# A change to a kernel

A Trainium2 kernel in raw Bass. Each change is traced through the code before it is run; then its result is given, and at the end why.

## The inputs

From the reference program:

~~~python
kernel_name = 'mk_adaln_ffn_d2_seqx_r4_6e4a70'
~~~

The reference program's inputs, by name, type and shape:

~~~text
x: float32 [64, 64, 256]
cond_512: float32 [64, 128]
L0_cond_weight: float32 [256, 256]
L0_cond_bias: float32 [256]
L0_cond_affine_w: float32 [256, 128]
L0_cond_affine_b: float32 [256]
L0_ffn_w1: float32 [1024, 256]
L0_ffn_conv_w: float32 [1024, 1, 3]
L0_ffn_conv_b: float32 [1024]
L0_ffn_w2: float32 [256, 1024]
L1_cond_W_dec: float32 [128, 7710]
L1_cond_b_dec: float32 [7710]
L1_cond_V: float32 [30, 256]
L1_ffn_W_fc: float32 [1024, 256]
L1_ffn_ln_w: float32 [1024]
L1_ffn_ln_b: float32 [1024]
L1_ffn_W_proj: float32 [256, 1024]
~~~

## The kernel

This version passes the check below. Parts that the changes do not touch are left out, as marked.

~~~python
from contextlib import ExitStack
import concourse.bass as bass
from concourse import mybir
F32 = mybir.dt.float32
F32R = mybir.dt.float32r
BF16 = mybir.dt.bfloat16
ALU = mybir.AluOpType
ACT = mybir.ActivationFunctionType
AX_X = mybir.AxisListType.X
P = 128
ROUND = 12582912.0
def adaln_ffn_program(
    nc: bass.Bass,
    x: bass.AP,
    x_t: bass.AP,
    cond_t: bass.AP,
    style_w: bass.AP,
    style_b: bass.AP,
    mod_w: bass.AP,
    mod_bias: bass.AP,
    w1_t: bass.AP,
    conv_w: bass.AP,
# ... lines 23 to 34 left out
):
    TOKENS, C = x.shape
    BATCHES = cond_t.shape[1]
    SEQ = TOKENS // BATCHES
    HID = w1_t.shape[2]
    RANK = dec_b.shape[2]
    CK = C // P
    HC = HID // P
    GT = 512
    GROUPS = TOKENS // GT
    GB = GT // SEQ
    TT = GT // P
    KP = 32
    WN = HID * C
    UNITS = CK * KP // 8
    GAIN = float(P) ** -0.5
    POOL_MUL = 4
    DVE_MUL = HC - POOL_MUL
    FIRST_LOOP = 2
    LAST_LOOP = GROUPS - 2
    with ExitStack() as ctx:
        def sb(name, shape, dt=F32):
            return ctx.enter_context(nc.sbuf_tensor(name, shape, dt))
        def pb(name, shape):
            return ctx.enter_context(nc.psum_tensor(name, shape, F32))
        def sem(name):
            return ctx.enter_context(nc.semaphore(name))
# ... lines 62 to 86 left out
        ones = sb("ones", [P, P])
        minus_half = sb("minus_half", [P, 1])
        unused = sb("unused", [P, 1])
        wsum = sb("wsum", [P, 4])
        wstat = sb("wstat", [P, 4, 4])
        xt_in = sb("xt_in", [P, 2, CK, GT])
# ... lines 93 to 117 left out
        raw = {
            "w1": hid[:, 0:4, :].rearrange("p a b -> p (a b)"),
            "w2": hid[:, 4:8, :].rearrange("p a b -> p (a b)"),
            "fc": gelu[:, 1, 0:4, :].rearrange("p a b -> p (a b)"),
            "proj": gelu[:, 1, 4:8, :].rearrange("p a b -> p (a b)"),
        }
        hbank = [pb(f"hbank{n}", [P, GT]) for n in range(4)]
        gbank = [pb(f"gbank{n}", [P, GT]) for n in range(2)]
        pbank = [pb(f"pbank{n}", [P, GT]) for n in range(2)]
        ld_style = sem("ld_style")
        ld_mod = sem("ld_mod")
        ld_w = {n: sem("ld_" + n) for n in raw}
# ... lines 130 to 132 left out
        ld_xt = [sem(f"ld_xt{n}") for n in range(2)]
# ... lines 134 to 141 left out
        wscale_step = sem("wscale_step")
# ... lines 143 to 147 left out
        u_copied = sem("u_copied")
# ... lines 149 to 189 left out
        z_split = sem("z_split")
        f_psum = sem("f_psum")
        gelu_done = sem("gelu_done")
        square_done = sem("square_done")
        square_used = sem("square_used")
        proj_psum = sem("proj_psum")
        ln_step = sem("ln_step")
        rstd_ready = sem("rstd_ready")
        def wait_past(eng, s, n):
            if not isinstance(n, int) or n > 0:
                eng.wait_ge(s, n)
        def unit_bank(unit):
            return hbank[unit - 2] if 2 <= unit < 6 else pbank[unit % 2]
        def num(g):
            j, s = g
            return s if isinstance(j, int) and j == 0 else 2 * j + s
        def half_of(g):
            j, s = g
            return s // 2 if isinstance(j, int) and j == 0 else j + s // 2
        def schedule(eng, step):
            for i in range(-1, FIRST_LOOP):
                step(0, i)
            with eng.Fori(FIRST_LOOP // 2, LAST_LOOP // 2) as j:
                step(j, 0)
                step(j, 1)
            for i in range(LAST_LOOP, GROUPS + 2):
                step(0, i)
        def stages(j, s):
            def at(d):
                if isinstance(j, int) and not 0 <= s + d < GROUPS:
                    return None
                return (j, s + d)
            return at(2), at(1), at(0), at(-1), at(-2)
        block = ctx.enter_context(nc.Block())
        @block.sync
        def _(sp):
            for h in range(2):
                sp.dma_start(cond_s[:, h * BATCHES:(h + 1) * BATCHES], cond_t).then_inc(ld_style, 16)
            sp.dma_start(stylew_s, style_w).then_inc(ld_style, 16)
            sp.dma_start(styleb_s[:, :], style_b).then_inc(ld_style, 16)
            sp.dma_start(modw_s[:, :, :], mod_w).then_inc(ld_mod, 16)
            sp.dma_start(bias_s[:, :], mod_bias.to_broadcast([P, C])).then_inc(ld_mod, 16)
            sp.dma_start(xt_in[:, 0, :, :], x_t[:, :, 0:GT]).then_inc(ld_xt[0], 16)
            sp.dma_start(raw["w1"], w1_t.rearrange("p a b -> p (a b)")).then_inc(ld_w["w1"], 16)
            sp.dma_start(raw["w2"], w2_t.rearrange("p a b -> p (a b)")).then_inc(ld_w["w2"], 16)
            sp.dma_start(convw_s[:, :, :], conv_w).then_inc(ld_conv, 16)
            sp.dma_start(convb_s[:, :], conv_b).then_inc(ld_conv, 16)
            sp.dma_start(xt_in[:, 1, :, :], x_t[:, :, GT:2 * GT]).then_inc(ld_xt[1], 16)
            sp.dma_start(raw["fc"], fc_t.rearrange("p a b -> p (a b)")).then_inc(ld_w["fc"], 16)
            sp.dma_start(raw["proj"], proj_t.rearrange("p a b -> p (a b)")).then_inc(ld_w["proj"], 16)
            sp.dma_start(decw_s, dec_w).then_inc(ld_dec, 16)
            sp.dma_start(decb_s[:, :, :], dec_b).then_inc(ld_dec, 16)
            sp.dma_start(declw_s, dec_last_w).then_inc(ld_dec, 16)
            sp.dma_start(declb_s, dec_last_b.to_broadcast([P, P])).then_inc(ld_dec, 16)
            sp.dma_start(v_s, v_t).then_inc(ld_ln, 16)
            sp.dma_start(lnw_s[:, :], ln_w).then_inc(ld_ln, 16)
            sp.dma_start(lnb_s[:, :], ln_b).then_inc(ld_ln, 16)
            def load_xt(g):
                n, p = num(g), g[1] % 2
                sp.wait_ge(xm_ready, CK * (n - 1))
                sp.dma_start(xt_in[:, p, :, :], x_t[:, :, bass.ds(n * GT, GT)]).then_inc(ld_xt[p], 16)
            def store(g):
                n = num(g)
                sp.wait_ge(pbank_free, 2 + TT * n + TT)
                sp.dma_start(out[bass.ds(n * GT, GT), :].rearrange("(t p) c -> p t c", p=P),
                             xs[:, bass.ds(n * TT * C, TT * C)].rearrange("p (t c) -> p t c", t=TT))\
                  .then_inc(stored, 16)
            load_xt((0, 2))
            load_xt((0, 3))
            sp.wait_ge(u_ready, 8)
            for g in range(GROUPS):
                sp.dma_start(xs_t[:, g, :].rearrange("p (t c) -> p t c", t=TT),
                             x[g * GT:(g + 1) * GT, :].rearrange("(t p) c -> p t c", p=P)).then_inc(ld_x, 16)
            with sp.Fori(0, GROUPS // 2 - 2) as j:
# ... lines 264 to 266 left out
            with sp.Fori(GROUPS // 2 - 2, GROUPS // 2) as j:
                for s in range(2):
                    store((j, s))
            sp.wait_ge(stored, 16 * GROUPS)
        @block.gpsimd
        def _(pool):
            nc.gpsimd.memset(ident[:, :], 0.0).then_inc(consts_ready, 1)
            nc.gpsimd.memset(ones[:, :], 1.0).then_inc(consts_ready, 1)
            nc.gpsimd.memset(minus_half[:, :], -0.5).then_inc(consts_ready, 1)
            nc.gpsimd.memset(square[:, :, 0:1], 0.0).then_inc(square_used, 4)
# ... lines 277 to 282 left out
            def modulate(g):
                n = num(g)
                pool.wait_ge(ld_xt[g[1] % 2], 16 * (half_of(g) + 1))
                pool.wait_ge(setup_dve, 2)
                wait_past(pool, y_psum, 2 * n)
                for k in range(CK):
                    nc.gpsimd.tensor_tensor(
                        xm[:, k, :].rearrange("p (b t) -> p b t", b=GB),
                        xt_in[:, g[1] % 2, k, :].rearrange("p (b t) -> p b t", b=GB),
                        style[:, k, bass.ds(n * GB, GB)].unsqueeze(2).broadcast_to([P, GB, SEQ]),
                        ALU.mult).then_inc(xm_ready, 1)
                pool.wait_ge(setup_dve, 5)
                nc.gpsimd.tensor_copy(
                    sel[:, :].rearrange("p (b t) -> p b t", b=GB),
                    ident2[:, bass.ds(n * GB, GB)].bitcast(F32).unsqueeze(2).broadcast_to([P, GB, SEQ])).then_inc(sel_ready, 1)
            def ternary(n, name, to, done):
                w = raw[name]
                pool.wait_ge(wscale_step, 5 + 4 * n + 3)
                nc.gpsimd.tensor_scalar(w, w, wstat[:, n, 2:3], ROUND, ALU.mult, ALU.add).then_inc(done, 1)
                pool.wait_ge(done, 1)
                nc.gpsimd.tensor_scalar(w, w, -ROUND, 1.0, ALU.add, ALU.mult).then_inc(done, 1)
                pool.wait_ge(done, 2)
                nc.gpsimd.tensor_scalar(to, w, 1.0, -1.0, ALU.min, ALU.max).then_inc(done, 1)
            def scaled_proj():
# ... lines 307 to 310 left out
                for c in range(HC):
                    nc.gpsimd.tensor_scalar(wst[:, c, 0:C], w[:, c * C:(c + 1) * C], lnw_s[:, c:c + 1], 0.0,
                                            ALU.mult, ALU.add).then_inc(proj_quant, 1)
            def inverse_root(g, t):
                pool.wait_ge(ln_step, 3 * (TT * num(g) + t) + 3)
                nc.gpsimd.tensor_tensor(rstd[:, t:t + 1], ln_stat[:, t, 4:5], minus_half[:, :], ALU.pow)\
                  .then_inc(rstd_ready, 1)
            def add_squares(g, chunks):
                n = num(g)
                total = square_sum[:, g[1] % 2, :]
                for c in chunks:
                    pool.wait_ge(square_done, HC * n + c + 1)
                    if c == 1:
                        nc.gpsimd.tensor_tensor(total, square[:, 0, :], square[:, 1, :], ALU.add)\
                          .then_inc(square_used, 2)
                    else:
                        pool.wait_ge(square_used, 4 + HC * n + c)
                        nc.gpsimd.tensor_tensor(total, total, square[:, c % 4, :], ALU.add)\
                          .then_inc(square_used, 1)
            def keep_x1(g):
                n = num(g)
                pool.wait_ge(l1_tables, 2)
                for t in range(TT):
                    pool.wait_ge(x1_ready, TT * n + t + 1)
                    nc.gpsimd.tensor_tensor(xs[:, bass.ds(n * TT * C + t * C, C)], x1[:, t, :], lnb_proj[:, :],
                                            ALU.add).then_inc(x1_kept, 1)
            def scale_hidden(g):
                n = num(g)
                pool.wait_ge(scale_ready, n + 1)
                for c in range(DVE_MUL, HC):
                    nc.gpsimd.tensor_tensor(hid[:, c, :], hid[:, c, :], scale_b[:, :], ALU.mult).then_inc(mul_pool, 1)
            def step(j, s):
                a2, a, b, d, e = stages(j, s)
                if e is not None:
                    add_squares(e, range(1, 5))
                if isinstance(j, int) and s == 0:
                    ternary(2, "fc", raw["fc"], fc_quant)
                    scaled_proj()
                if a2 is not None:
                    modulate(a2)
                if e is not None:
                    add_squares(e, range(5, HC))
                if d is not None:
                    keep_x1(d)
                if e is not None:
                    inverse_root(e, 0)
                    inverse_root(e, 1)
                if b is not None:
                    scale_hidden(b)
                if e is not None:
                    inverse_root(e, 2)
                    inverse_root(e, 3)
            modulate((0, 0))
            ternary(1, "w2", w2q[:, :, :].rearrange("p a b -> p (a b)"), w2_quant)
            schedule(pool, step)
        @block.scalar
        def _(act):
            act.wait_ge(consts_ready, 7)
            act.wait_ge(setup_dve, 4)
            nc.scalar.activation(demod_b[:, 0, 0:C], demod_b[:, 1, 0:C], ACT.Sqrt).then_inc(setup_act, 1)
            def weight_sum(n, name):
                act.wait_ge(ld_w[name], 16)
                nc.scalar.activation(hq[:, 0:4, :].rearrange("p a b -> p (a b)"), raw[name], ACT.Abs,
                                     accum_out=wsum[:, n:n + 1]).then_inc(wsum_ready, 1)
                act.wait_ge(wsum_ready, n + 1)
            def centre_tap(n, c):
                act.wait_ge(h_psum, HC * n + c + 1)
                wait_past(act, hq_ready, HC // 2 * n)
                act.wait_ge(ld_conv, 32)
                nc.scalar.activation(hid[:, c, :], hbank[c % 4][:, :], ACT.Identity, bias=convb_s[:, c:c + 1],
                                     scale=convw_s[:, c, 1:2]).then_inc(tap1_done, 1)
            def silu(n, c):
                act.wait_ge(conv_done, HC * n + c + 1)
                nc.scalar.activation(hid[:, c, :], hid[:, c, :], ACT.Silu).then_inc(silu_done, 1)
            def take_demod(g, u):
                n = num(g)
                act.wait_ge(demod_psum, 2 * n + u + 1)
                wait_past(act, y_scaled, 2 * n)
                if isinstance(n, int) and n == 0:
                    act.wait_ge(setup_dve, 12)
                nc.scalar.activation(demod_b[:, u, :], gbank[0][:, :], ACT.Copy).then_inc(demod_ready, 1)
            def gelu_chunk(g, c):
                n, p = num(g), g[1] % 2
                act.wait_ge(f_psum, HC * n + c + 1)
                if c == 0:
                    act.wait_ge(l1_tables, 2)
                nc.scalar.activation(gelu[:, p, c, :], hbank[c % 4][:, :], ACT.Gelu).then_inc(gelu_done, 1)
            def square_chunk(g, c):
                n, p = num(g), g[1] % 2
                act.wait_ge(gelu_done, HC * n + c + 1)
                act.wait_ge(square_used, HC * n + c + 1)
                nc.scalar.activation(square[:, c % 4, :], gelu[:, p, c, :], ACT.Square).then_inc(square_done, 1)
            def take_x1t(g):
                n = num(g)
                for k in range(CK):
                    act.wait_ge(x1t_psum, 2 * n + k + 1)
                    wait_past(act, z_psum, n)
# ... lines 408 to 413 left out
            def take_u(g):
                n = num(g)
                act.wait_ge(u_copied, UNITS)
                wait_past(act, z_psum, n)
                for k in range(CK):
# ... lines 419 to 433 left out
            def load_table(function):
                nc.scalar.activation(unused[:, :], minus_half[:, :], function)
# ... lines 436 to 477 left out
        def _(dve):
            dve.wait_ge(setup_pe, 1)
            for k in range(CK):
                nc.vector.tensor_scalar(style[:, k, :], hbank[0][:, k * BATCHES:(k + 1) * BATCHES], GAIN,
                                        styleb_s[:, k:k + 1], ALU.mult, ALU.add).then_inc(setup_dve, 1)
            style_sq = u_g[:, :, 0:2, :, :].rearrange("p k b q r -> p k (b q r)")[:, :, 0:2 * BATCHES]
            mod_sq = x1_t[:, :, 0:C]
            dve.wait_ge(ld_mod, 32)
            nc.vector.tensor_tensor(mod_sq, modw_s[:, :, :], modw_s[:, :, :], ALU.mult).then_inc(wscale_step, 1)
            dve.wait_ge(setup_dve, 2)
            nc.vector.tensor_tensor(style_sq[:, :, 0:BATCHES], style[:, :, :], style[:, :, :], ALU.mult)\
              .then_inc(wscale_step, 1)
            nc.vector.tensor_tensor(style_sq[:, :, BATCHES:2 * BATCHES], style[:, :, :], style[:, :, :], ALU.mult)\
              .then_inc(setup_dve, 1)
            dve.wait_ge(setup_pe, 2)
            ssum, root, t1, t2 = demod_b[:, 1, 0:C], demod_b[:, 0, 0:C], demod_b[:, 1, C:2 * C], demod_b[:, 0, C:2 * C]
            nc.vector.tensor_scalar(ssum, hbank[1][:, 0:C], 1e-8, None, ALU.add).then_inc(setup_dve, 1)
            dve.wait_ge(consts_ready, 7)
            nc.vector.tensor_tensor(ident2[:, :], ident[:, 0:BATCHES], ident[:, BATCHES:2 * BATCHES], ALU.add)\
# ... lines 497 to 499 left out
            dve.wait_ge(setup_dve, 6)
            nc.vector.tensor_tensor(t1, t1, ssum, ALU.mult).then_inc(setup_dve, 1)
            dve.wait_ge(setup_dve, 7)
            nc.vector.tensor_tensor(t1, t1, root, ALU.add).then_inc(setup_dve, 1)
            dve.wait_ge(setup_dve, 8)
            nc.vector.tensor_scalar(t1, t1, 0.5, None, ALU.mult).then_inc(setup_dve, 1)
            dve.wait_ge(setup_dve, 9)
            nc.vector.reciprocal(t2, t1).then_inc(setup_dve, 1)
            nc.vector.tensor_tensor(root, t1, bias_s[:, :], ALU.mult).then_inc(setup_dve, 1)
            dve.wait_ge(setup_dve, 11)
            nc.vector.tensor_copy(demod_parts[:, :], t2).then_inc(wscale_step, 1)
            nc.vector.tensor_copy(bias_parts[:, :], root).then_inc(wscale_step, 1)
            dve.wait_ge(wscale_step, 4)
            nc.vector.tensor_tensor(demod_parts[64:128, :], demod_b[64:128, 0, C:2 * C],
                                    demod_parts[64:128, :].bitcast(F32), ALU.subtract).then_inc(wscale_step, 1)
            nc.vector.tensor_tensor(bias_parts[64:128, :], demod_b[64:128, 0, 0:C],
                                    bias_parts[64:128, :].bitcast(F32), ALU.subtract).then_inc(setup_dve, 1)
            dve.wait_ge(wscale_step, 5)
            def weight_scale(n):
                done = 5 + 4 * n
                dve.wait_ge(wtotal_ready, n + 1)
                nc.vector.tensor_scalar(wstat[:, n, 0:1], pbank[n % 2][:, 0:1], 1.0 / WN, None, ALU.mult)\
                  .then_inc(wscale_step, 1)
                dve.wait_ge(wscale_step, done + 1)
                if n < 2:
                    nc.vector.tensor_scalar(wstat[:, n, 1:2], wstat[:, n, 0:1], 1e-5, None, ALU.max)\
                      .then_inc(wscale_step, 1)
                else:
                    nc.vector.tensor_scalar(wstat[:, n, 1:2], wstat[:, n, 0:1], 1e-6, None, ALU.add)\
                      .then_inc(wscale_step, 1)
                dve.wait_ge(wscale_step, done + 2)
                nc.vector.reciprocal(wstat[:, n, 2:3], wstat[:, n, 1:2]).then_inc(wscale_step, 1)
                dve.wait_ge(wscale_step, done + 3)
                nc.vector.reciprocal(wstat[:, n, 3:4], wstat[:, n, 2:3]).then_inc(wscale_step, 1)
                dve.wait_ge(wscale_step, done + 4)
            def ternary_w1():
                w = raw["w1"]
                nc.vector.tensor_scalar(w, w, wstat[:, 0, 2:3], ROUND, ALU.mult, ALU.add).then_inc(w1_quant, 1)
                dve.wait_ge(w1_quant, 1)
                nc.vector.tensor_scalar(w, w, -ROUND, 1.0, ALU.add, ALU.min).then_inc(w1_quant, 1)
                dve.wait_ge(w1_quant, 2)
                nc.vector.tensor_scalar(w1q[:, :, :].rearrange("p a b -> p (a b)"), w, -1.0, None, ALU.max)\
                  .then_inc(w1_quant, 1)
            def decoder_unit(unit):
                k, r = divmod(unit, KP // 8)
                r *= 8
                m = min(8, RANK - r)
                dve.wait_ge(ld_dec, 64)
                dve.wait_ge(u_ready, unit + 1)
                nc.vector.tensor_tensor(
                    u_all[:, k, :, r:r + m].rearrange("p b r -> p r b"),
                    unit_bank(unit)[:, 0:m * BATCHES].rearrange("p (r b) -> p r b", r=m),
                    decb_s[:, k, r:r + m].unsqueeze(2).broadcast_to([P, m, BATCHES]),
                    ALU.add).then_inc(u_copied, 1)
            def decoder_last():
                dve.wait_ge(u_ready, UNITS + 1)
                nc.vector.tensor_tensor(u_last, pbank[0][:, 0:P], declb_s, ALU.add).then_inc(u_last_step, 1)
                dve.wait_ge(u_last_step, 1)
                nc.vector.tensor_copy(u_last_parts[:, :], u_last).then_inc(u_last_step, 1)
                dve.wait_ge(u_last_step, 2)
                nc.vector.tensor_tensor(u_last_parts[64:128, :], u_last[64:128, :],
                                        u_last_parts[64:128, :].bitcast(F32), ALU.subtract)\
                  .then_inc(u_last_step, 1)
            def combined_weight():
                for m in range(2):
                    cols = slice(m * GT, (m + 1) * GT)
                    dve.wait_ge(g_ready, m + 1)
                    nc.vector.tensor_copy(g_parts[:, cols], pbank[m][:, :]).then_inc(g_step, 1)
                    dve.wait_ge(g_step, 3 * m + 1)
                    for q in (1, 3):
                        rows = slice(q * KP, q * KP + KP)
                        nc.vector.tensor_tensor(g_parts[rows, cols], pbank[m][rows, :],
                                                g_parts[rows, cols].bitcast(F32), ALU.subtract)\
                          .then_inc(g_step, 1)
            def norm_tables():
                dve.wait_ge(lnsum_ready, 1)
                nc.vector.tensor_scalar(wst_mean[:, :], pbank[0][:, 0:C], -1.0 / HID, None, ALU.mult)\
                  .then_inc(l1_tables, 1)
                nc.vector.tensor_copy(lnb_proj[:, :], pbank[0][:, C:2 * C]).then_inc(l1_tables, 1)
                dve.wait_ge(l1_tables, 1)
                nc.vector.tensor_tensor(wst[:, :, 0:C], wst[:, :, 0:C],
                                        wst_mean[:, :].unsqueeze(1).broadcast_to([P, HC, C]), ALU.add)\
                  .then_inc(pbank_free, 2)
            def demodulate(g, u):
                n = num(g)
                dve.wait_ge(y_psum, 2 * n + u + 1)
                dve.wait_ge(demod_ready, 2 * n + u + 1)
                wait_past(dve, xqt_psum, 2 * n)
                nc.vector.tensor_tensor(y[:, 2 * u:2 * u + 2, :].rearrange("p t c -> p (t c)"), gbank[1][:, :],
                                        demod_b[:, u, :], ALU.mult).then_inc(y_scaled, 1)
            def clip(g):
                n = num(g)
                dve.wait_ge(y_scaled, 2 * n + 2)
                nc.vector.tensor_scalar(y[:, :, :], y[:, :, :], 256.0, -256.0, ALU.min, ALU.max)\
                  .then_inc(y_clipped, 1)
                dve.wait_ge(y_clipped, n + 1)
                nc.vector.tensor_reduce(y_stat[:, 0, :], y[:, :, :], AX_X, ALU.max,
                                        apply_absolute_value=True).then_inc(y_maxed, 1)
            def quantise(g):
                n = num(g)
                dve.wait_ge(y_maxed, n + 1)
                nc.vector.tensor_scalar(y_stat[:, 1, :], y_stat[:, 0, :], 1e-5, None, ALU.max).then_inc(y_scale, 1)
                dve.wait_ge(y_scale, 5 * n + 1)
                nc.vector.reciprocal(y_stat[:, 2, :], y_stat[:, 1, :]).then_inc(y_scale, 1)
                dve.wait_ge(y_scale, 5 * n + 2)
                nc.vector.tensor_scalar(y_stat[:, 3, :], y_stat[:, 2, :], 127.0, None, ALU.mult).then_inc(y_scale, 1)
                dve.wait_ge(y_scale, 5 * n + 3)
                nc.vector.reciprocal(y_stat[:, 4, :], y_stat[:, 3, :]).then_inc(y_scale, 1)
                for t in range(TT):
                    nc.vector.tensor_scalar(y[:, t, :], y[:, t, :], y_stat[:, 3, t:t + 1], ROUND, ALU.mult,
                                            ALU.add).then_inc(y_rounded, 1)
                    if t == 0:
                        dve.wait_ge(y_scale, 5 * n + 4)
                        nc.vector.tensor_scalar(y_back[:, :], y_stat[:, 4, :], wstat[:, 0, 3:4], None, ALU.mult)\
                          .then_inc(y_scale, 1)
                dve.wait_ge(y_scale, 5 * n + 5)
                for t in range(TT):
                    dve.wait_ge(y_rounded, TT * n + t + 1)
                    nc.vector.tensor_scalar(y[:, t, :], y[:, t, :], -ROUND, y_back[:, t:t + 1], ALU.add,
                                            ALU.mult).then_inc(xq_ready, 1)
            def low_part(g, k):
                n = num(g)
                dve.wait_ge(xq_hi_ready, 2 * n + k + 1)
                wait_past(dve, h_psum, HC * n)
                nc.vector.tensor_tensor(xq_lo[:, k, :], gbank[k][:, :], xq_hi[:, k, :].bitcast(F32),
                                        ALU.subtract).then_inc(xq_lo_ready, 1)
            def tap0(n, c):
# ... lines 627 to 629 left out
                nc.vector.scalar_tensor_tensor(out=o[:, :, 1:SEQ], in0=h[:, :, 0:SEQ - 1], scalar=convw_s[:, c, 0:1],
                                               in1=o[:, :, 1:SEQ], op0=ALU.mult, op1=ALU.add).then_inc(tap0_done, 1)
            def tap2(n, c):
                dve.wait_ge(tap0_done, HC * n + c + 1)
# ... lines 634 to 638 left out
            def hidden_max(g, u):
                n = num(g)
                dve.wait_ge(silu_done, HC * n + HC)
                wait_past(dve, max_t_psum, n)
                half = slice(u * GT // 2, (u + 1) * GT // 2)
                nc.vector.tensor_reduce(hid_max[:, half], hid[:, :, half].rearrange("p c t -> p t c"), AX_X, ALU.max,
                                        apply_absolute_value=True).then_inc(hid_maxed, 1)
            def hidden_scale(g):
                n = num(g)
                dve.wait_ge(max_t_psum, n + 1)
                wait_past(dve, scale_psum, n)
                nc.vector.tensor_reduce(h_stat[:, 0, :], gbank[0][:, :].rearrange("p (t q) -> p t q", t=TT), AX_X,
                                        ALU.max).then_inc(h_scale, 1)
                dve.wait_ge(h_scale, 6 * n + 1)
                nc.vector.tensor_scalar(h_stat[:, 1, :], h_stat[:, 0, :], 1e-5, None, ALU.max).then_inc(h_scale, 1)
                dve.wait_ge(h_scale, 6 * n + 2)
                nc.vector.reciprocal(h_stat[:, 2, :], h_stat[:, 1, :]).then_inc(h_scale, 1)
                dve.wait_ge(h_scale, 6 * n + 3)
                nc.vector.tensor_scalar(h_stat[:, 3, :], h_stat[:, 2, :], 127.0, None, ALU.mult).then_inc(h_scale, 1)
                dve.wait_ge(h_scale, 6 * n + 4)
                nc.vector.reciprocal(h_stat[:, 4, :], h_stat[:, 3, :]).then_inc(h_scale, 1)
                dve.wait_ge(h_scale, 6 * n + 5)
                nc.vector.tensor_scalar(h_back[:, :], h_stat[:, 4, :], wstat[:, 1, 3:4], None, ALU.mult)\
                  .then_inc(h_scale, 1)
# ... lines 663 to 680 left out
            def residual(g, u):
                n = num(g)
                dve.wait_ge(h_scale, 6 * n + 6)
                dve.wait_ge(ld_x, 16 * GROUPS)
                for t in range(2 * u, 2 * u + 2):
                    dve.wait_ge(w2_psum, 2 * n + u + 1)
                    wait_past(dve, x1t_psum, 2 * n)
                    wait_past(dve, x1_kept, TT * n)
                    nc.vector.scalar_tensor_tensor(
                        out=x1[:, t, :], in0=gbank[t // 2][:, (t % 2) * C:(t % 2 + 1) * C], scalar=h_back[:, t:t + 1],
                        in1=xs[:, bass.ds(n * TT * C + t * C, C)], op0=ALU.mult, op1=ALU.add).then_inc(x1_ready, 1)
            def split_z(g):
                n = num(g)
                dve.wait_ge(z_high, n + 1)
                nc.vector.tensor_tensor(z_parts[64:128, :], gbank[1][64:128, :], z_parts[64:128, :].bitcast(F32),
                                        ALU.subtract).then_inc(z_split, 1)
            def ln_tile(g, t):
                n = num(g)
                at = 3 * (TT * n + t)
                dve.wait_ge(proj_psum, TT * n + t + 1)
                nc.vector.tensor_scalar(ln_stat[:, t, 0:3], pbank[t % 2][:, C:C + 3], 1.0 / HID, None, ALU.mult)\
                  .then_inc(ln_step, 1)
                dve.wait_ge(ln_step, at + 1)
                nc.vector.scalar_tensor_tensor(out=ln_stat[:, t, 3:4], in0=ln_stat[:, t, 0:1],
                                               scalar=ln_stat[:, t, 1:2], in1=ln_stat[:, t, 2:3], op0=ALU.mult,
                                               op1=ALU.add).then_inc(ln_step, 1)
                dve.wait_ge(ln_step, at + 2)
                nc.vector.tensor_scalar(ln_stat[:, t, 4:5], ln_stat[:, t, 3:4], 0.0, 1e-5, ALU.max, ALU.add)\
                  .then_inc(ln_step, 1)
            def finish_tile(g, t):
                n = num(g)
                dve.wait_ge(rstd_ready, TT * n + t + 1)
                dve.wait_ge(x1_kept, TT * n + t + 1)
                xo = xs[:, bass.ds(n * TT * C + t * C, C)]
                nc.vector.scalar_tensor_tensor(out=xo, in0=pbank[t % 2][:, 0:C], scalar=rstd[:, t:t + 1], in1=xo,
                                               op0=ALU.mult, op1=ALU.add)\
                  .then_inc(pbank_free, 1)
            def conv(g, chunks):
                n = num(g)
                for c in chunks:
                    if c == 0:
                        tap0(n, 0)
                    if c + 1 < HC:
                        tap0(n, c + 1)
                    tap2(n, c)
            def step(j, s):
                _, a, b, d, e = stages(j, s)
                setup = s if isinstance(j, int) else None
                for c in range(HC):
                    if b is not None:
                        conv(b, [c])
                    if setup == 0 and c in (4, 6):
                        decoder_unit(c // 2 - 2)
                    if c in (1, 3) and a is not None:
                        demodulate(a, c // 2)
                    if c in (5, 6) and d is not None:
                        residual(d, c - 5)
                if setup == 1:
                    norm_tables()
                if a is not None:
                    clip(a)
                    quantise(a)
                if setup == -1:
                    weight_scale(2)
                    weight_scale(3)
                if setup == 0:
                    decoder_unit(2)
                    decoder_unit(3)
                if e is not None:
                    ln_tile(e, 0)
                if b is not None:
                    hidden_max(b, 0)
                if d is not None:
                    split_z(d)
                if e is not None:
                    finish_tile(e, 0)
                if a is not None:
                    low_part(a, 0)
                if setup == 0:
                    decoder_unit(4)
                    decoder_unit(5)
                if b is not None:
                    hidden_max(b, 1)
                    hidden_scale(b)
                if a is not None:
                    low_part(a, 1)
                if e is not None:
                    ln_tile(e, 1)
                if setup == 0:
                    decoder_unit(6)
                    decoder_unit(7)
                    decoder_last()
                if e is not None:
                    finish_tile(e, 1)
                if b is not None:
                    hidden_quantise(b, range(0, 4, 2))
                    hidden_quantise(b, range(4, HC, 2))
                if e is not None:
                    ln_tile(e, 2)
                    finish_tile(e, 2)
                if setup == 0:
                    combined_weight()
                if e is not None:
                    ln_tile(e, 3)
                    finish_tile(e, 3)
            weight_scale(0)
            weight_scale(1)
            ternary_w1()
            schedule(dve, step)
        @block.tensor
        def _(pe):
            pe.wait_ge(ld_style, 64)
            for k in range(CK):
                mm = nc.tensor.matmul(hbank[0][:, k * BATCHES:(k + 1) * BATCHES], stylew_s[:, k * P:(k + 1) * P],
                                      cond_s[:, 0:BATCHES], start=True, stop=True)
            mm.then_inc(setup_pe, 1)
            pe.wait_ge(setup_dve, 3)
            pe.wait_ge(wscale_step, 2)
            style_sq = u_g[:, :, 0:2, :, :].rearrange("p k b q r -> p k (b q r)")[:, :, 0:2 * BATCHES]
            for k in range(CK):
                mm = nc.tensor.matmul(
                    hbank[1][:, 0:C],
                    style_sq[:, k, :],
                    x1_t[:, k, 0:C], start=(k == 0), stop=(k == CK - 1))
            mm.then_inc(setup_pe, 1)
            def weight_total(n):
                pe.wait_ge(wsum_ready, n + 1)
                pe.wait_ge(consts_ready, 7)
                if n >= 2:
                    pe.wait_ge(wscale_step, 5 + 4 * (n - 2) + 1)
                nc.tensor.matmul(pbank[n % 2][:, 0:1], ones[:, :], wsum[:, n:n + 1], start=True, stop=True)\
                  .then_inc(wtotal_ready, 1)
            def decoder_unit(unit):
                k, r = divmod(unit, KP // 8)
                r *= 8
                pe.wait_ge(ld_dec, 64)
                if unit < 2:
                    pe.wait_ge(wscale_step, 5 + 4 * (2 + unit) + 1)
                elif unit < 6:
                    pe.wait_ge(conv_done, HC)
                else:
                    pe.wait_ge(u_copied, unit - 5)
                for q in range(min(8, RANK - r)):
                    mm = nc.tensor.matmul(unit_bank(unit)[:, q * BATCHES:(q + 1) * BATCHES],
                                          decw_s[:, r + q, k * P:(k + 1) * P], cond_s[:, 0:BATCHES],
                                          start=True, stop=True)
                mm.then_inc(u_ready, 1)
            def decoder_last():
                pe.wait_ge(u_copied, UNITS - 1)
                nc.tensor.matmul(pbank[0][:, 0:P], cond_s[:, :], declw_s, start=True, stop=True)\
                  .then_inc(u_ready, 1)
            def combined_weight():
                pe.wait_ge(ld_ln, 48)
                pe.wait_ge(fc_quant, 3)
                pe.wait_ge(u_copied, UNITS)
                pe.wait_ge(u_last_step, 1)
                w = raw["fc"].rearrange("p (k n) -> p k n", k=CK)
                for m in range(2):
                    for k in range(CK):
                        mm = nc.tensor.matmul(pbank[m][:, :], v_s[:, k, :], w[:, k, m * GT:(m + 1) * GT],
                                              start=(k == 0), stop=(k == CK - 1))
                    mm.then_inc(g_ready, 1)
            def norm_tables():
                pe.wait_ge(g_step, 6)
                pe.wait_ge(proj_quant, 3 + HC)
                for c in range(HC):
                    nc.tensor.matmul(pbank[0][:, 0:C], ones[:, :], wst[:, c, 0:C], start=(c == 0), stop=(c == HC - 1))
                for c in range(HC):
                    mm = nc.tensor.matmul(pbank[0][:, C:2 * C], lnb_s[:, c:c + 1].broadcast_to([P, P]),
                                          raw["proj"][:, c * C:(c + 1) * C], start=(c == 0), stop=(c == HC - 1))
                mm.then_inc(lnsum_ready, 1)
# ... lines 852 to 879 left out
            def transpose_xq(g):
                n = num(g)
                pe.wait_ge(xq_ready, TT * n + TT)
                for k in range(CK):
                    if k == 0:
                        pe.wait_ge(demod_ready, 2 * n + 2)
                        wait_past(pe, x1t_ready, 2 * (n - 1))
                    else:
                        pe.wait_ge(y_scaled, 2 * n + 2)
                        wait_past(pe, z_split, n - 1)
                    for t in range(TT):
                        mm = nc.tensor.transpose(gbank[k][:, t * P:(t + 1) * P], y[:, t, k * P:(k + 1) * P],
                                                 ident[:, :])
                    mm.then_inc(xqt_psum, 1)
            def hidden(g, c, after_gelu):
                n = num(g)
                if c == 0:
                    pe.wait_ge(xq_lo_ready, 2 * n + 2)
                    if isinstance(n, int) and n == 0:
                        pe.wait_ge(w1_quant, 3)
                    if isinstance(n, int) and n == 1:
                        pe.wait_ge(u_copied, UNITS)
                if c >= 4:
                    pe.wait_ge(conv_done, HC * n + c - 3)
                else:
                    wait_past(pe, conv_done, HC * (n - 1) + c + 5)
                    if after_gelu:
                        wait_past(pe, gelu_done, HC * (n - 2) + c + 5)
                parts = [(q, k) for q in (xq_hi, xq_lo) for k in range(CK)]
                for m, (q, k) in enumerate(parts):
                    mm = nc.tensor.matmul(hbank[c % 4][:, :], w1q[:, k, c * P:(c + 1) * P], q[:, k, :],
                                          start=(m == 0), stop=(m == len(parts) - 1))
                mm.then_inc(h_psum, 1)
            def transpose_max(g):
                n = num(g)
                pe.wait_ge(hid_maxed, 2 * n + 2)
                if not isinstance(n, int) or n + 1 < GROUPS:
                    pe.wait_ge(xq_lo_ready, 2 * (n + 1) + 1)
                else:
# ... lines 919 to 923 left out
            def spread_scale(g):
                n = num(g)
                pe.wait_ge(h_scale, 6 * n + 4)
                for t in range(TT):
                    mm = nc.tensor.matmul(gbank[0][:, t * P:(t + 1) * P], h_stat[:, 3, t:t + 1].broadcast_to([P, P]),
                                          ident[:, :], start=True, stop=True)
                mm.then_inc(scale_psum, 1)
            def second(g, u):
# ... lines 932 to 936 left out
                if not isinstance(n, int) or n + 2 < GROUPS:
                    pe.wait_ge(y_scaled if u else demod_ready, 2 * (n + 2) + 2)
                elif u == 0:
                    pe.wait_ge(scale_ready, n + 1)
# ... lines 941 to 950 left out
            def transpose_x1(g):
                n = num(g)
                pe.wait_ge(x1_ready, TT * n + TT)
                for k in range(CK):
                    for t in range(TT):
                        mm = nc.tensor.transpose(gbank[k][:, t * P:(t + 1) * P], x1[:, t, k * P:(k + 1) * P],
                                                 ident[:, :])
                    mm.then_inc(x1t_psum, 1)
            def low_rank(g):
                n = num(g)
                pe.wait_ge(x1t_ready, 2 * n + 2)
                pe.wait_ge(u_taken, 2 * n + 2)
                if isinstance(n, int) and n == 0:
                    pe.wait_ge(u_last_step, 3)
                nc.tensor.matmul(gbank[1][:, :].rearrange("p (b t) -> p b t", b=GB), u_last_parts[:, :],
                                 ident2[:, bass.ds(n * GB, GB)].unsqueeze(2).broadcast_to([P, GB, SEQ]),
                                 start=True, stop=False)
                for b in range(GB):
                    for k in range(CK):
                        mm = nc.tensor.matmul(gbank[1][:, b * SEQ:(b + 1) * SEQ],
                                              u_g[:, k, b, :, :].rearrange("p q r -> p (q r)"),
                                              x1_t[:, k, b * SEQ:(b + 1) * SEQ], start=False,
                                              stop=(b == GB - 1 and k == CK - 1))
                mm.then_inc(z_psum, 1)
            def fc(g, chunks, after_conv):
                n = num(g)
                if isinstance(n, int) and n == 0:
                    pe.wait_ge(g_step, 6)
                for c in chunks:
                    if c == 0:
                        pe.wait_ge(z_split, n + 1)
                    if c >= 4:
                        pe.wait_ge(gelu_done, HC * n + c - 3)
                    elif after_conv:
                        pe.wait_ge(conv_done, HC * (n + 1) + c + 5)
                    else:
                        wait_past(pe, gelu_done, HC * (n - 1) + c + 5)
                        wait_past(pe, conv_done, HC * n + c + 5)
                    nc.tensor.matmul(hbank[c % 4][:, :], g_parts[:, c * P:(c + 1) * P], z_parts[:, :], start=True,
                                     stop=True).then_inc(f_psum, 1)
            def project(g, t, chunks):
                n, p = num(g), g[1] % 2
# ... lines 993 to 999 left out
                if HC - 1 in chunks:
                    pe.wait_ge(square_used, 4 + HC * n + HC)
                    nc.tensor.matmul(pj[:, C + 2:C + 3], square_sum[:, p, t * P:(t + 1) * P], ones[:, 0:1], start=True,
                                     stop=True).then_inc(proj_psum, 1)
            def step(j, s):
                _, a, b, d, e = stages(j, s)
                setup = s if isinstance(j, int) else None
                place = [0]
                def fill(n):
                    if e is not None:
                        for m in range(place[0], place[0] + n):
                            project(e, m // HC, [m % HC])
                    place[0] += n
                for c in range(HC):
                    if b is not None:
                        hidden(b, c, not isinstance(j, int) or s >= 2)
                    if setup == 0 and c in (3, 5):
                        decoder_unit(c // 2 - 1)
                    if c in (2, 4) and a is not None:
                        modulated(a, c // 2 - 1)
                    if c in (5, 6) and d is not None:
                        second(d, c - 5)
                fill(7)
                if d is not None:
                    transpose_x1(d)
                if setup == 1:
                    norm_tables()
                if setup == 0:
                    decoder_unit(2)
                    decoder_unit(3)
                if setup == -1:
                    weight_total(2)
                    weight_total(3)
                fill(4)
                if d is not None:
                    low_rank(d)
                fill(4)
                if a is not None:
                    transpose_xq(a)
                if setup == 0:
                    decoder_unit(4)
                    decoder_unit(5)
                for c in range(4):
                    if d is not None:
                        fc(d, [c], b is not None)
                fill(5)
                if b is not None:
                    transpose_max(b)
                if setup == 0:
                    decoder_unit(6)
                fill(3)
                if b is not None:
                    spread_scale(b)
                if setup == 0:
                    decoder_unit(7)
                    decoder_last()
                    combined_weight()
                for c in range(4, HC):
                    if d is not None:
                        fc(d, [c], b is not None)
                    fill(2)
                fill(TT * HC - place[0])
            weight_total(0)
            weight_total(1)
            schedule(pe, step)
def _layout(i):
    import numpy as np
    def rows(a):
        a = np.asarray(a)
        return np.ascontiguousarray(a.reshape(a.shape[0] // 128, 128, -1).transpose(1, 0, 2))
    x = np.asarray(i["x"])
    b, s, c = x.shape
# ... lines 1072 to 1075 left out
    def quarters(a):
        a = np.asarray(a)
        padded = np.zeros((*a.shape[:-1], 32), a.dtype)
        padded[..., :rank] = a
        return np.ascontiguousarray(np.tile(padded, (1,) * (a.ndim - 1) + (4,)))
    def column(a):
        return np.ascontiguousarray(np.asarray(a).reshape(-1, 128).T)
# ... lines 1083 to 1104 left out
def kernel(**inputs):
# ... lines 1106 to 1111 left out
    for name, a in _layout(inputs).items():
        arrays[f"in_{name}"] = a
        args[name] = nc.dram_tensor(f"in_{name}", a.shape, _mybir.dt.from_np(a.dtype), kind="ExternalInput").ap()
    shape = _np.asarray(inputs["x"]).shape
    args["out"] = nc.dram_tensor("out", (shape[0] * shape[1], shape[2]), F32, kind="ExternalOutput").ap()
# ... lines 1117 to 1120 left out
~~~

## The check

Each version is built for the chip and then run in the instruction-level simulator with its race detector on. The run must end, and the outputs must be finite and agree with the reference within bounds. A version can fail by a data race, a semaphore race, a deadlock, NaN or inf, wrong values, a read of memory that it has not written, or a refusal by the build. The simulator fills memory that was never written with NaN and refuses most reads of bytes that still belong to an earlier tile.

## Change 1, to the kernel above

~~~diff
--- before.py
+++ after.py
@@ -199,7 +199,9 @@
             if not isinstance(n, int) or n > 0:
                 eng.wait_ge(s, n)
         def unit_bank(unit):
-            return hbank[unit - 2] if 2 <= unit < 6 else pbank[unit % 2]
+            return pbank[unit % 2] if unit < 4 else hbank[unit - 4]
+        def total_bank(n):
+            return pbank[n] if n < 2 else hbank[n]
         def num(g):
             j, s = g
             return s if isinstance(j, int) and j == 0 else 2 * j + s
@@ -234,13 +236,13 @@
             sp.dma_start(raw["w2"], w2_t.rearrange("p a b -> p (a b)")).then_inc(ld_w["w2"], 16)
             sp.dma_start(convw_s[:, :, :], conv_w).then_inc(ld_conv, 16)
             sp.dma_start(convb_s[:, :], conv_b).then_inc(ld_conv, 16)
-            sp.dma_start(xt_in[:, 1, :, :], x_t[:, :, GT:2 * GT]).then_inc(ld_xt[1], 16)
-            sp.dma_start(raw["fc"], fc_t.rearrange("p a b -> p (a b)")).then_inc(ld_w["fc"], 16)
-            sp.dma_start(raw["proj"], proj_t.rearrange("p a b -> p (a b)")).then_inc(ld_w["proj"], 16)
             sp.dma_start(decw_s, dec_w).then_inc(ld_dec, 16)
             sp.dma_start(decb_s[:, :, :], dec_b).then_inc(ld_dec, 16)
             sp.dma_start(declw_s, dec_last_w).then_inc(ld_dec, 16)
             sp.dma_start(declb_s, dec_last_b.to_broadcast([P, P])).then_inc(ld_dec, 16)
+            sp.dma_start(raw["fc"], fc_t.rearrange("p a b -> p (a b)")).then_inc(ld_w["fc"], 16)
+            sp.dma_start(raw["proj"], proj_t.rearrange("p a b -> p (a b)")).then_inc(ld_w["proj"], 16)
+            sp.dma_start(xt_in[:, 1, :, :], x_t[:, :, GT:2 * GT]).then_inc(ld_xt[1], 16)
             sp.dma_start(v_s, v_t).then_inc(ld_ln, 16)
             sp.dma_start(lnw_s[:, :], ln_w).then_inc(ld_ln, 16)
             sp.dma_start(lnb_s[:, :], ln_b).then_inc(ld_ln, 16)
@@ -341,6 +343,7 @@
                     nc.gpsimd.tensor_tensor(hid[:, c, :], hid[:, c, :], scale_b[:, :], ALU.mult).then_inc(mul_pool, 1)
             def step(j, s):
                 a2, a, b, d, e = stages(j, s)
+                first = isinstance(j, int) and s == 1
                 if e is not None:
                     add_squares(e, range(1, 5))
                 if isinstance(j, int) and s == 0:
@@ -350,13 +353,15 @@
                     modulate(a2)
                 if e is not None:
                     add_squares(e, range(5, HC))
-                if d is not None:
+                if d is not None and not first:
                     keep_x1(d)
                 if e is not None:
                     inverse_root(e, 0)
                     inverse_root(e, 1)
                 if b is not None:
                     scale_hidden(b)
+                if first:
+                    keep_x1(d)
                 if e is not None:
                     inverse_root(e, 2)
                     inverse_root(e, 3)
@@ -392,7 +397,7 @@
             def gelu_chunk(g, c):
                 n, p = num(g), g[1] % 2
                 act.wait_ge(f_psum, HC * n + c + 1)
-                if c == 0:
+                if c == 0 and not (isinstance(n, int) and n == 0):
                     act.wait_ge(l1_tables, 2)
                 nc.scalar.activation(gelu[:, p, c, :], hbank[c % 4][:, :], ACT.Gelu).then_inc(gelu_done, 1)
             def square_chunk(g, c):
@@ -518,7 +523,7 @@
             def weight_scale(n):
                 done = 5 + 4 * n
                 dve.wait_ge(wtotal_ready, n + 1)
-                nc.vector.tensor_scalar(wstat[:, n, 0:1], pbank[n % 2][:, 0:1], 1.0 / WN, None, ALU.mult)\
+                nc.vector.tensor_scalar(wstat[:, n, 0:1], total_bank(n)[:, 0:1], 1.0 / WN, None, ALU.mult)\
                   .then_inc(wscale_step, 1)
                 dve.wait_ge(wscale_step, done + 1)
                 if n < 2:
@@ -730,35 +735,29 @@
                     if b is not None:
                         conv(b, [c])
                     if setup == 0 and c in (4, 6):
-                        decoder_unit(c // 2 - 2)
+                        decoder_unit(c // 2)
                     if c in (1, 3) and a is not None:
                         demodulate(a, c // 2)
                     if c in (5, 6) and d is not None:
                         residual(d, c - 5)
-                if setup == 1:
-                    norm_tables()
                 if a is not None:
                     clip(a)
                     quantise(a)
                 if setup == -1:
-                    weight_scale(2)
-                    weight_scale(3)
-                if setup == 0:
-                    decoder_unit(2)
-                    decoder_unit(3)
+                    decoder_unit(0)
+                    decoder_unit(1)
                 if e is not None:
                     ln_tile(e, 0)
                 if b is not None:
                     hidden_max(b, 0)
+                if setup == 0:
+                    decoder_unit(4)
                 if d is not None:
                     split_z(d)
                 if e is not None:
                     finish_tile(e, 0)
                 if a is not None:
                     low_part(a, 0)
-                if setup == 0:
-                    decoder_unit(4)
-                    decoder_unit(5)
                 if b is not None:
                     hidden_max(b, 1)
                     hidden_scale(b)
@@ -767,9 +766,12 @@
                 if e is not None:
                     ln_tile(e, 1)
                 if setup == 0:
-                    decoder_unit(6)
-                    decoder_unit(7)
+                    for unit in range(5, UNITS):
+                        decoder_unit(unit)
                     decoder_last()
+                if setup == -1:
+                    weight_scale(2)
+                    weight_scale(3)
                 if e is not None:
                     finish_tile(e, 1)
                 if b is not None:
@@ -780,6 +782,8 @@
                     finish_tile(e, 2)
                 if setup == 0:
                     combined_weight()
+                if setup == 1:
+                    norm_tables()
                 if e is not None:
                     ln_tile(e, 3)
                     finish_tile(e, 3)
@@ -806,20 +810,18 @@
             def weight_total(n):
                 pe.wait_ge(wsum_ready, n + 1)
                 pe.wait_ge(consts_ready, 7)
-                if n >= 2:
-                    pe.wait_ge(wscale_step, 5 + 4 * (n - 2) + 1)
-                nc.tensor.matmul(pbank[n % 2][:, 0:1], ones[:, :], wsum[:, n:n + 1], start=True, stop=True)\
+                nc.tensor.matmul(total_bank(n)[:, 0:1], ones[:, :], wsum[:, n:n + 1], start=True, stop=True)\
                   .then_inc(wtotal_ready, 1)
             def decoder_unit(unit):
                 k, r = divmod(unit, KP // 8)
                 r *= 8
                 pe.wait_ge(ld_dec, 64)
                 if unit < 2:
-                    pe.wait_ge(wscale_step, 5 + 4 * (2 + unit) + 1)
-                elif unit < 6:
+                    pe.wait_ge(wscale_step, 5 + 4 * unit + 1)
+                elif unit < 4:
+                    pe.wait_ge(u_copied, unit - 1)
+                else:
                     pe.wait_ge(conv_done, HC)
-                else:
-                    pe.wait_ge(u_copied, unit - 5)
                 for q in range(min(8, RANK - r)):
                     mm = nc.tensor.matmul(unit_bank(unit)[:, q * BATCHES:(q + 1) * BATCHES],
                                           decw_s[:, r + q, k * P:(k + 1) * P], cond_s[:, 0:BATCHES],
@@ -897,6 +899,7 @@
                     pe.wait_ge(xq_lo_ready, 2 * n + 2)
                     if isinstance(n, int) and n == 0:
                         pe.wait_ge(w1_quant, 3)
+                        pe.wait_ge(wscale_step, 5 + 4 * 4)
                     if isinstance(n, int) and n == 1:
                         pe.wait_ge(u_copied, UNITS)
                 if c >= 4:
@@ -1014,7 +1017,7 @@
                     if b is not None:
                         hidden(b, c, not isinstance(j, int) or s >= 2)
                     if setup == 0 and c in (3, 5):
-                        decoder_unit(c // 2 - 1)
+                        decoder_unit(c // 2 + 1)
                     if c in (2, 4) and a is not None:
                         modulated(a, c // 2 - 1)
                     if c in (5, 6) and d is not None:
@@ -1022,23 +1025,21 @@
                 fill(7)
                 if d is not None:
                     transpose_x1(d)
-                if setup == 1:
-                    norm_tables()
                 if setup == 0:
-                    decoder_unit(2)
-                    decoder_unit(3)
+                    decoder_unit(4)
+                    decoder_unit(5)
                 if setup == -1:
-                    weight_total(2)
-                    weight_total(3)
+                    decoder_unit(0)
+                    decoder_unit(1)
                 fill(4)
                 if d is not None:
                     low_rank(d)
                 fill(4)
                 if a is not None:
                     transpose_xq(a)
-                if setup == 0:
-                    decoder_unit(4)
-                    decoder_unit(5)
+                if setup == -1:
+                    weight_total(2)
+                    weight_total(3)
                 for c in range(4):
                     if d is not None:
                         fc(d, [c], b is not None)
@@ -1050,6 +1051,8 @@
                 fill(3)
                 if b is not None:
                     spread_scale(b)
+                if setup == 1:
+                    norm_tables()
                 if setup == 0:
                     decoder_unit(7)
                     decoder_last()
~~~

### Trace

1. The hunks, in order.
   - `unit_bank`: units 0-3 go to `pbank[0,1,0,1]` and units 4-7 to `hbank[0..3]`. New `total_bank`: totals 0,1 in `pbank`, totals 2,3 in `hbank[2]`, `hbank[3]`.
   - sync: the dec loads move before fc/proj, and `xt_in[:, 1]` moves later.
   - gpsimd: in step s=1, `keep_x1` moves after `scale_hidden`.
   - scalar: `gelu_chunk` drops its `l1_tables` wait for n = 0.
   - vector: `weight_scale` reads `total_bank(n)`; units 0,1 move to step -1; 2,3 go inside the conv loop; 4 goes after the first `hidden_max`; 5-7 come before `decoder_last`; `weight_scale(2,3)` follows the `low_part` calls; `norm_tables` follows `hidden_quantise`.
   - tensor: `weight_total` loses its `wscale_step` wait; the `decoder_unit` waits are rewritten; `hidden(0,0)` waits `wscale_step` 21; units, totals 2,3 and `norm_tables` move.

2. Constants. `u_g`/`x1_t` use k = 0,1 and `combined_weight` has two 512-column halves, which fits HID 1024, HC = 8, CK = 2. UNITS = 2·32/8 = 8. Steps run -1, 0, 1, then the loop. At -1, a = 0. At 0, a = 1, b = 0. At 1, a = 2, b = 1, d = 0.

3. sync loads. The initial `dma_start`s contain no wait, before or after, and the Trainium skill's DMA page says that one issuing queue does not order DMA completion. So the old list already allowed any completion order, and each consumer has its own semaphore (`ld_dec` 64, `ld_w[...]` 16, `ld_xt[1]` 16). `load_xt((0,2))` still comes after all of them. Nothing changes in what must hold.

4. Totals 0,1 and units 0,1 in `pbank`. Does unit 0 overwrite a total not yet read? Unit 0 waits `5 + 4 * unit + 1` = 6 and unit 1 waits 10. The five setup increments bring `wscale_step` to 5; `weight_scale(0)` adds four, the first being the read of `total_bank(0)`, giving 6. The first op of `weight_scale(1)` gives 10. Both reads are done at those values.

5. Totals 2,3 in `hbank[2]`, `hbank[3]`. Earlier printed users of hbank are only `hbank[0]` (style) and `hbank[1]` (demod sum), so the removed wait guarded the old pbank reuse. `modulated` is partly left out, but its consumers read `gbank[0]` and `gbank[1]`. The write precedes the read by `wtotal_ready` n+1. What of the next writer, `hidden(0,2)`? `hidden(0,0)` waits `5 + 4 * 4` = 21, and `weight_scale(3)` ends at 5 + 12 + 4 = 21. The reads are over before any group-0 hidden matmul.

6. Can that 21 wait form a cycle? Tensor in step -1: units 0,1, then `transpose_xq(0)`, then totals 2,3, then step 0. Vector in step -1: quantise(0), units 0,1, low_part 0 and 1, then `weight_scale(2)`, `(3)`. `transpose_xq(0)` needs `xq_ready` from quantise, before units on vector; units on tensor need only `ld_dec` and `wscale_step` ≤ 10. `low_part` needs ACT's high part. ACT's step is left out, but the old tensor order had totals 2,3 before `transpose_xq(0)`, with vector scaling before `low_part`, so the weight sums could not have depended on `xq_hi` of group 0. The chain ends at loads. gpsimd `ternary(2)` waits 16, in its step 0. No cycle in the printed lines.

7. Units 2,3, reusing `pbank[0]`, `pbank[1]`. Tensor at c = 3 issues `decoder_unit(3//2+1)` = 2, at c = 5 unit 3. They wait `u_copied` 1 and 2, which are the vector reads of units 0 and 1. Vector at c = 4 takes 4//2 = 2, at c = 6 takes 3. `u_ready` order is 0..7 on both sides, so unit+1 names the right matmul. Tensor at hidden(0,4) waits `conv_done` 1, from vector's conv c = 0, before vector's unit 2 at c = 4; no circular hold.

8. Units 4-7 in `hbank[0..3]`. They wait `conv_done` 8, all of group 0's conv. The printed `centre_tap` feeds `tap1_done` and `tap2` follows `tap0_done`; the last reads in tap0/tap2 are partly left out, though the same threshold guarded all four hbanks in the old unit mapping. Next writer: `hidden(1,0)` waits `u_copied` UNITS = 8, with n = 1 an int at step 1. All four reads are closed.

9. Step 0 order. Tensor: 4, 5, transpose_xq(1), transpose_max(0), 6, spread_scale(0), 7, last, combined. Vector: quantise(1), hidden_max half 0, unit 4, low_part(1,0), hidden_max half 1, hidden_scale(0), low_part(1,1), 5, 6, 7, last. Does vector's 6 wait on something waiting for vector? Unit 6 follows `transpose_max`, which needs `hid_maxed` 2 and `xq_lo_ready` 3, both before vector's unit 5. `spread_scale` needs `h_scale` 4, also before. Unit 7 follows. `decoder_last` waits `u_copied` 7 and overwrites `pbank[0]`, whose last reader was unit 2 (`u_copied` 3). `combined_weight` waits 8 and `u_last_step` 1, so both pbanks are free. The sync wait `u_ready` 8 still means every read of `decw_s`.

10. `norm_tables` in step 1. Tensor waits `g_step` 6 and `proj_quant` 11, from step 0, so `pbank[0]` and `pbank[1]` have been read. It comes after `spread_scale(1)`, needing `h_scale` 10 from vector's `hidden_scale(1)`, before vector's `norm_tables`. Vector reaches `norm_tables` after `hidden_quantise(1)`, which may need gpsimd's multiplications. Would gpsimd be stuck in `keep_x1(0)` on `l1_tables` 2? No: with `first` true, `scale_hidden(1)` goes first, then `keep_x1(0)`. d is (0,0), not None.

11. ACT in step 1. If gelu of group 0 precedes `take_scale(1)` on ACT, the old wait would have held it; now n = num((0,0)) = 0, an int, skips it. f_psum 5 needs tensor's fc c = 4, behind tensor `norm_tables`, which has no vector dependency within step 1. So that order also moves. Does the dropped wait expose memory? `raw["fc"]` and `raw["proj"]` lie in `gelu[:, 1, ...]`; group 0 writes p = 0. Group 1 runs in the loop with n not an int, so `l1_tables` 2 still comes before the write over proj. Lines 93-117 are left out, so another alias of `gelu[:, 0]` cannot be ruled out.

12. Later users. `residual(1)` in step 2 waits `x1_kept` 4, from the late `keep_x1(0)`, which needs only vector's step 1. `norm_tables` on vector adds `pbank_free` 2 before step 2; the wait in `project` is left out, but group 0's projection is in step 2 and the count is the same. `finish_tile(0,0)` also waits `x1_kept` 1.

13. Earlier writes to `u_all` in step -1. Its placement is left out. It stays live for every `take_u`, and the printed setup operations on vector precede it; nothing printed reads it under another name.

14. Operands. `total_bank(n)[:, 0:1]` is PSUM read by vector and written by matmul, both legal; each matmul output is at most one 2 KiB bank. Counting semaphores moved keep one incrementing engine each.

15. Forecast: every moved access has an ordering line. The riskiest is total 3 in `hbank[3]` against group 0's hidden matmuls, closed by `pe.wait_ge(wscale_step, 5 + 4 * 4)`. What remains is hidden aliasing and ACT's left-out step order. A pass is expected.

Verdict before the run: it passes the check (chance of passing: 83 in 100).

### Result

The version passed the check.

## Why change 1 passed

A near version deadlocked:

~~~text
DeadlockException: Deadlock detected!
simulate(): machine quiescent with 15 timeline(s) still parked — deadlock:
  Core 0: ACT waits for DVE, DVE waits for ACT.
  The program has branches, so an instruction said to be still to come may never run.
  Core 0: ACT is stuck at I-899 (Activation, kernel.py:402): l1_tables (Sem130) is 0 and must be >= 2. DVE I-1977 (TensorScalarPtr, kernel.
~~~

From that version to this one:

~~~diff
--- before.py
+++ after.py
@@ -398,5 +398,5 @@
                 n, p = num(g), g[1] % 2
                 act.wait_ge(f_psum, HC * n + c + 1)
-                if c == 0:
+                if c == 0 and not (isinstance(n, int) and n == 0):
                     act.wait_ge(l1_tables, 2)
                 nc.scalar.activation(gelu[:, p, c, :], hbank[c % 4][:, :], ACT.Gelu).then_inc(gelu_done, 1)
~~~

The place most easily broken is group 0's gelu. In step 1 `norm_tables` on vector now stands after `hidden_quantise(b, ...)`, so `l1_tables` reaches 2 only once group 1 has been quantised.

The near version kept `if c == 0:` in `gelu_chunk`. Its message shows ACT stuck at an Activation with `l1_tables` 0 where 2 is needed, and ACT and DVE waiting for each other. ACT runs its queue in order, so every later activation was held too. Which of them DVE needed is not named in the printed part of the message; likely one that feeds `hidden_quantise` of group 1. ACT's `step` and `take_scale` are left out.

`if c == 0 and not (isinstance(n, int) and n == 0):` removes that wait for group 0 only. The code allows it: the wait protects `raw["fc"]` and `raw["proj"]`, which lie in `gelu[:, 1, ...]`, while group 0 writes `gelu[:, 0, ...]`. Group 1 reaches the gelu stage with `n` no longer a Python int, so its wait for 2 remains.

Pool runs `scale_hidden(b)` before `keep_x1(d)` when `first` holds; this keeps it out of a like circle with DVE if `hidden_quantise`, whose lines are left out, waits for Pool's multiplications. A version without that swap was not run. The rule comes from the code: a wait must not precede, on its own queue, work that its incrementer needs.

On a chip. No chip run of this version is shown, and a pass in the simulator leaves that open.

The trace in hindsight. Step 11 decided it: it found that the old wait "would have held it" if group 0's gelu precedes `take_scale(1)` on ACT, and that group 0 now skips that wait, with `raw` in half 1 of `gelu`. Step 10 closed the matching Pool order.



Steps 6, 11 and 13 rested partly on left-out lines: ACT's order, further aliases of `gelu` and the place of `u_all`. Step 8 leaned on unprinted parts of `tap0` and `tap2`. The pass settles these doubts for the simulator only. Step 15 named total 3 in `hbank[3]` as the riskiest access; the near version's run points at the gelu wait instead.

To carry over. When a producer is moved later on its queue, check each wait on its semaphore for work queued behind that wait which the producer now needs; before dropping such a wait, check which buffer half it protected for that group.
